# A change to a kernel

A Trainium2 kernel in Tile for eight cores. Each change is traced through the code before it is run; then its result is given, and at the end why.

## The inputs

From the reference program:

~~~python
kernel_name = 'mk_metaformer_d1_conv_nchw256_r4_142b62'
_drawn_inputs = setup_float32
def setup_float32(seed: int=0):
    np.random.seed(seed)
    _w = jnp.asarray
    def _rec_inputs():
        import jax
        import jax.numpy as jnp
        _gk = jax.random.key(0)
        x = -0.0003929 + 0.9999 * jax.random.normal(jax.random.fold_in(_gk, 1), (16, 64, 32, 32), jnp.float32)
        return x
    x = _rec_inputs()
    def _L0_conv_setup():
        import jax, jax.numpy as jnp
        import numpy as np
        from jax import lax
        DN = ('NCHW', 'OHWI', 'NCHW')
        key = jax.random.key(0)
        k1, k2 = jax.random.split(key)
        N, C_IN, H, W, C_OUT, K = (16, 64, 32, 32, 64, 3)
        x = jax.random.normal(k1, (N, C_IN, H, W), dtype=jnp.float32)
        stdv = 1.0 / np.sqrt(C_IN * K * K)
        weight = jax.random.uniform(k2, (C_OUT, K, K, C_IN), dtype=jnp.float32, minval=-stdv, maxval=stdv)
        return {'x': x, 'weight': weight}
    _L0_conv_all = _L0_conv_setup()
    _L0_conv_in = {k: v for k, v in _L0_conv_all.items() if k in ('weight',)}
    del _L0_conv_all
    def _L0_ffn_setup():
        import math
        import jax, jax.numpy as jnp
        import numpy as np
        CAPACITY_FACTOR = 1.25
        TOP_K = 2
        LN_EPS = 1e-05
        def _layer_norm(x, gamma, beta):
            mu = jnp.mean(x, axis=-1, keepdims=True)
            var = jnp.var(x, axis=-1, keepdims=True)
            return (x - mu) * jax.lax.rsqrt(var + LN_EPS) * gamma + beta
        key = jax.random.key(0)
        ks = jax.random.split(key, 4)
        B, S, D, F, E = (8, 1024, 64, 128, 8)
        x = jax.random.normal(ks[0], (B, S, D), dtype=jnp.float32)
        Wr = jax.random.normal(ks[1], (D, E), dtype=jnp.float32) / np.sqrt(D)
        br = jnp.zeros((E,), jnp.float32)
        W1 = jax.random.normal(ks[2], (E, D, F), dtype=jnp.float32) / np.sqrt(D)
        b1 = jnp.zeros((E, F), jnp.float32)
        W2 = jax.random.normal(ks[3], (E, F, D), dtype=jnp.float32) / np.sqrt(F)
        b2 = jnp.zeros((E, D), jnp.float32)
        gamma = jnp.ones((D,), jnp.float32)
        beta = jnp.zeros((D,), jnp.float32)
        return {'x': x, 'Wr': Wr, 'br': br, 'W1': W1, 'b1': b1, 'W2': W2, 'b2': b2, 'gamma': gamma, 'beta': beta}
    _L0_ffn_all = _L0_ffn_setup()
    _L0_ffn_in = {k: v for k, v in _L0_ffn_all.items() if k in ('Wr', 'br', 'W1', 'b1', 'W2', 'b2', 'gamma', 'beta')}
    del _L0_ffn_all
    return {'x': x, 'L0_conv_weight': _L0_conv_in['weight'], 'L0_ffn_Wr': _L0_ffn_in['Wr'], 'L0_ffn_br': _L0_ffn_in['br'], 'L0_ffn_W1': _L0_ffn_in['W1'], 'L0_ffn_b1': _L0_ffn_in['b1'], 'L0_ffn_W2': _L0_ffn_in['W2'], 'L0_ffn_b2': _L0_ffn_in['b2'], 'L0_ffn_gamma': _L0_ffn_in['gamma'], 'L0_ffn_beta': _L0_ffn_in['beta']}
def setup_float32(seed=0):
    import zlib
    import numpy as np
    out = dict(_drawn_inputs(seed))
    spreads = {'L0_ffn_br': (0.0, 0.1),
     'L0_ffn_b1': (0.0, 0.8),
     'L0_ffn_b2': (0.0, 0.8),
     'L0_ffn_gamma': (1.0, 0.6),
     'L0_ffn_beta': (0.0, 0.8)}
    factors = {'L0_ffn_Wr': 8.0}
    for name, (base, spread) in spreads.items():
        noise = np.random.default_rng([zlib.crc32(name.encode()), seed]).standard_normal(out[name].shape)
        drawn = base * np.exp(spread * noise) if base else spread * noise
        out[name] = jnp.asarray(drawn.astype(out[name].dtype))
    for name, factor in factors.items():
        out[name] = (out[name] * factor).astype(out[name].dtype)
    return out
def setup_inputs():
    return {k: jnp.asarray(v).astype(jnp.bfloat16) for k, v in setup_float32(0).items()}
~~~

## The kernel

This version passes the check below.

~~~python
import concourse.bass as bass
import concourse.tile as tile
from concourse import mybir
from concourse.libnrt import PhysicalAddress, get_dma_mask_from_physical, logical_to_physical_core_id
F32 = mybir.dt.float32
BF = mybir.dt.bfloat16
I32 = mybir.dt.int32
U32 = mybir.dt.uint32
ACT = mybir.ActivationFunctionType
ALU = mybir.AluOpType
AX = mybir.AxisListType
ET = mybir.EngineType
GROUPS = [list(range(8))]
WARM = (19, 2, 3, 1)
FILL = 2
EPS_HI = 1.0013580322265625e-05
EPS_LO = 1e-5 - EPS_HI
PIECES = [(0, 0, 256), (0, 256, 256), (1, 0, 256), (1, 256, 256)]
def input_shard_spec():
    return {"x": (("core_a", "core_b", "hbm"), None, None, None)}
def kernel(tc, ins, outs):
    nc = tc.nc
    out = outs[0]
    V, S, P, G = nc.vector, nc.scalar, nc.tensor, nc.gpsimd
    x_d = ins["x"][:, :, :, :].rearrange("n c h w -> (n c) (h w)")
    with tc.sbuf_pool(name="sb", bufs=1) as sb, tc.psum_pool(name="ps", bufs=1) as ps, tc.manual_schedule():
        uid = [0]
        def T(shape, dt, name):
            return sb.tile(shape, dt, name=name, tag=name)
        def PB(shape, dt, bank):
            uid[0] += 1
            return ps.tile(shape, dt, name=f"ps{uid[0]}", tag=f"ps{uid[0]}", offset=2048 * bank)
        half = lambda h: slice(64 * h, 64 * h + 64)
        xs = T([128, 1024], BF, "xs")
        wraw = T([64, 9, 64], BF, "wraw")
        w1z = [T([128, 8, 128], BF, f"w1z{h}") for h in range(2)]
        wr = T([128, 16], BF, "wr")
        gam = T([128, 2], BF, "gam")
        w2 = T([128, 8, 64], BF, "w2")
        b1r = T([8, 128], BF, "b1r")
        b2r = T([8, 64], BF, "b2r")
        br1 = T([1, 8], BF, "br1")
        rwall = T([16, 8], F32, "rwall")
        NP = len(PIECES)
        every = [T([128, 8, n], BF, f"every{k}") for k, (_, _, n) in enumerate(PIECES)]
        mine = [e[:, 0, :] for e in every]
        X0 = 17 * 32
        nc.scalar.dma_start(out=wraw[:], in_=ins["L0_conv_weight"][:, :, :, :].rearrange("o a b i -> o (a b) i"))
        nc.sync.dma_start(out=xs[:, 0:X0], in_=x_d[:, 0:X0])
        nc.sync.dma_start(out=xs[:, X0:1024], in_=x_d[:, X0:1024])
        S.preload_act_table_set("natural_log_exp_and_others")
        warm = T([128, 512], BF, "warm")
        V.memset(warm[:], 0.0)
        V.memset(wr[:], 0.0)
        for h in range(2):
            nc.sync.dma_start(out=wr[half(h), 8 * h:8 * h + 8], in_=ins["L0_ffn_Wr"][:, :])
        nc.sync.dma_start(out=br1[:], in_=ins["L0_ffn_br"][:].unsqueeze(0))
        nc.sync.dma_start(out=w2[:], in_=ins["L0_ffn_W2"][:, :, :].rearrange("e f d -> f e d"))
        nc.sync.dma_start(out=b2r[:], in_=ins["L0_ffn_b2"][:, :])
        nc.sync.dma_start(out=b1r[:], in_=ins["L0_ffn_b1"][:, :])
        for h in range(2):
            nc.sync.dma_start(out=w1z[h][half(h)], in_=ins["L0_ffn_W1"][:, :, :].rearrange("e d f -> d e f"))
        for h in range(2):
            nc.sync.dma_start(out=gam[half(h), 0:1], in_=ins["L0_ffn_gamma"][:].unsqueeze(1))
            nc.sync.dma_start(out=gam[half(h), 1:2], in_=ins["L0_ffn_beta"][:].unsqueeze(1))
        with tc.collective(replica_groups=GROUPS, shared_outs=[rwall[:], *[e[:] for e in every]], sems=1 + 2 * NP) as cc:
            ident = T([128, 128], BF, "ident")
            G.memset(ident[:], 0.0)
            G.affine_select(out=ident[:], in_=ident[:], compare_op=ALU.not_equal, fill=1.0, base=0,
                            pattern=[[-1, 128]], channel_multiplier=1)
            cneg = T([128, 128], BF, "cneg")
            V.memset(cneg[:], 0.0)
            for h in range(2):
                V.memset(cneg[half(h), half(h)], -1.0 / 64)
            bones = T([128, 2], BF, "bones")
            V.memset(bones[:], 0.0)
            for h in range(2):
                V.memset(bones[half(h), h:h + 1], 1.0 / 64)
            onesb = T([1, 512], BF, "onesb")
            V.memset(onesb[:], 1.0)
            eps = T([2, 16], BF, "eps")
            V.memset(eps[:], EPS_LO)
            V.memset(eps[0:1], EPS_HI)
            ones2 = T([2, 128], BF, "ones2")
            V.memset(ones2[:], 1.0)
            capf = T([16, 128], F32, "capf")
            V.memset(capf[:], 1024.0 / 2560.0)
            cm = T([128, 128], BF, "cm")
            V.tensor_tensor(cm[:], cneg[:], ident[:], ALU.add)
            ci = T([64, 2, 2, 64], BF, "ci")
            for k in range(2):
                V.tensor_scalar(ci[:, k, 0], cm[:64, :64], 0.5 - k, None, ALU.mult)
                V.tensor_scalar(ci[:, k, 1], ident[:64, :64], 0.5 - k, None, ALU.mult)
            xb = T([128, 34, 34], BF, "xb")
            xp = T([128, 34, 32], BF, "xp")
            G.memset(xb[:, 0, :], 0.0)
            G.memset(xb[:, 33, :], 0.0)
            G.memset(xb[:, 1:33, 0:1], 0.0)
            G.memset(xb[:, 1:33, 33:34], 0.0)
            G.memset(xp[:, 0, :], 0.0)
            G.memset(xp[:, 33, :], 0.0)
            rr2 = T([128, 2, 18], BF, "rr2")
            G.memset(rr2[:], 0.0)
            id38 = T([128, 128], BF, "id38")
            G.tensor_scalar(id38[:], ident[:], 0.375, None, ALU.mult)
            G.tensor_scalar(wr[:], wr[:], 1.0 / 1024, None, ALU.mult)
            mask = T([2, 2, 8], F32, "mask")
            G.memset(mask[:], 0.5)
            G.affine_select(out=mask[:], in_=mask[:], compare_op=ALU.is_equal, fill=0.0, base=0,
                            pattern=[[-1, 2], [0, 8]], channel_multiplier=1)
            ones2f = T([2, 128], F32, "ones2f")
            G.memset(ones2f[:], 1.0)
            for h in range(2):
                G.memset(w1z[h][half(1 - h)], 0.0)
            b2d = T([8, 2, 64], BF, "b2d")
            for h in range(2):
                G.tensor_copy(b2d[:, h, :], b2r[:])
            w2a = T([128, 8, 32], F32, "w2a")
            G.tensor_tensor(w2a[:], w2[:, :, 0:32], w2[:, :, 32:64], ALU.add)
            n = 16
            while n:
                G.tensor_tensor(w2a[:, :, 0:n], w2a[:, :, 0:n], w2a[:, :, n:2 * n], ALU.add)
                n //= 2
            w2m = T([128, 8], F32, "w2m")
            G.tensor_scalar(w2m[:], w2a[:, :, 0], 1.0 / 64, None, ALU.mult)
            w2c = T([128, 8, 64], BF, "w2c")
            G.tensor_tensor(w2c[:], w2[:], w2m[:].unsqueeze(2).broadcast_to([128, 8, 64]), ALU.subtract)
            gb2 = T([128, 2], F32, "gb2")
            G.tensor_copy(gb2[:], gam[:])
            gamf, betf = gb2[:, 0:1], gb2[:, 1:2]
            wm_ps = PB([128, 512], F32, 7)
            def busy(n, dst, cols=128):
                for _ in range(n):
                    P.matmul(dst[:, 0:cols], warm[:, 0:128], warm[:, 0:cols], start=True, stop=True)
            busy(WARM[0], wm_ps)
            sg = T([64, 12, 64], BF, "sg")
            gp = T([64, 9, 64], BF, "gp")
            sgv = sg[:, 0:9].rearrange("o (a b) i -> o a b i", a=3)
            p1 = T([128, 32, 32], BF, "p1")
            c_ps = [PB([128, 16, 32], F32, 4 + k) for k in range(2)]
            cv = [c[:].rearrange("p a b -> p (a b)") for c in c_ps]
            P.matmul(cv[0], cm[:], xs[:, 0:512], start=True, stop=True)
            P.matmul(cv[1][:, 0:32], cm[:], xs[:, 512:X0], start=True, stop=True)
            busy(WARM[1], wm_ps)
            P.matmul(cv[1][:, 32:512], cm[:], xs[:, X0:1024], start=True, stop=True)
            busy(WARM[2], wm_ps)
            S.activation(sg[:, 0:3], wraw[:, 0:3], ACT.Sign)
            V.tensor_scalar(gp[:, 3:9], wraw[:, 3:9], 0.0, None, ALU.is_gt)
            V.scalar_tensor_tensor(sg[:, 3:9], wraw[:, 3:9], 0.0, gp[:, 3:9], ALU.is_lt, ALU.subtract)
            S.activation(xb[:, 1:17, 1:33], c_ps[0][:], ACT.Sign)
            S.activation(xb[:, 17:18, 1:33], c_ps[1][:, 0:1, :], ACT.Sign)
            V.tensor_tensor(sg[:, 9:12], sgv[:, :, 0], sgv[:, :, 1], ALU.mult)
            V.tensor_tensor(sg[:, 9:12], sg[:, 9:12], sgv[:, :, 2], ALU.mult)
            wtc_ps = [PB([128, 4, 64], F32, b) for b in range(3)]
            wtc = T([128, 12, 64], BF, "wtc")
            wtr = T([128, 12, 64], BF, "wtr")
            def wtrans(dst, which, t):
                for f in range(2):
                    P.matmul(dst[half(f)], sg[:, t], ci[:, 1 if 3 <= t <= 9 else 0, which], start=True, stop=True)
            for t in range(12):
                wtrans(wtc_ps[t // 4][:, t % 4], 0, t)
            for b in range(3):
                S.activation(wtc[:, 4 * b:4 * b + 4], wtc_ps[b][:], ACT.Copy)
            S.activation(xb[:, 18:33, 1:33], c_ps[1][:, 1:16, :], ACT.Sign)
            for a, b in ((0, 17), (17, 32)):
                V.tensor_tensor(p1[:, a:b, :], xb[:, a + 1:b + 1, 0:32], xb[:, a + 1:b + 1, 2:34], ALU.mult)
                V.tensor_tensor(xp[:, a + 1:b + 1, :], p1[:, a:b, :], xb[:, a + 1:b + 1, 1:33], ALU.mult)
            def conv(dst, w, center, q, taps):
                for t in taps:
                    for h in range(2):
                        for f in range(2):
                            r0 = 16 * q + 8 * f
                            if t == 0:
                                lhsT = center[half(h), half(h)]
                                rhs = xs[half(h), r0 * 32:r0 * 32 + 256].rearrange("p (a b) -> p a b", b=32)
                            elif t < 10:
                                kh, kw = divmod(t - 1, 3)
                                lhsT = w[half(h), t - 1, :]
                                rhs = xb[half(h), r0 + kh:r0 + kh + 8, kw:kw + 32]
                            else:
                                lhsT = w[half(h), t - 1, :]
                                rhs = xp[half(h), r0 + t - 10:r0 + t - 2, :]
                            P.matmul(dst[h][half(f)], lhsT, rhs, start=(t == 0), stop=(t == 12), skip_group_check=True)
            c2_ps = [[PB([128, 8, 32], F32, (6 if q == 0 else 4) + h) for h in range(2)] for q in range(2)]
            sm = PB([128, 512], F32, 3)
            v2_ps = [sm[:, 8 * q:8 * q + 8] for q in range(2)]
            g_ps = [PB([128, 64], F32, 6)[:]]
            lgt = PB([128, 24], F32, 7)
            rwb_ps = lgt[:, 0:16]
            ld_ps = lgt[:, 16:24]
            bw_ps = PB([128, 512], F32, 2)
            b_ps = bw_ps[:, 0:24]
            c2b = T([128, 2, 512], BF, "c2b")
            sq2 = T([128, 2, 512], BF, "sq2")
            lv = T([128, 2, 8], F32, "lv")
            gb = T([128, 2, 8, 8], BF, "gb")
            xt = T([128, 2, 512], BF, "xt")
            def add_eps(dst):
                P.matmul(dst, ones2[:], eps[:, 0:dst.shape[1]], start=True, stop=False, skip_group_check=True)
            def variance(dst, blocks):
                for j, b in enumerate(blocks):
                    P.matmul(dst[:, 2 * j:2 * j + 2], b, bones[:], start=False, stop=True, skip_group_check=True)
            def evac(q):
                src = [c2_ps[q][i][:].rearrange("p a b -> p (a b)") for i in range(2)]
                cs = slice(q * 256, q * 256 + 256)
                S.activation(sq2[:, 0, cs], src[0], ACT.Square)
                V.tensor_copy(c2b[:, 1, cs], src[1])
                S.activation(c2b[:, 0, cs], src[0], ACT.Copy)
                V.tensor_tensor(sq2[:, 1, cs], c2b[:, 1, cs], c2b[:, 1, cs], ALU.mult)
            def blocks(q):
                return [(h, q * 256 + b * 128) for h in range(2) for b in range(2)]
            def var2(q):
                variance(v2_ps[q], [sq2[:, h, c:c + 128] for h, c in blocks(q)])
            def rstd2(q):
                S.activation(rr2[:, q].rearrange("p (h c) -> p h c", h=2)[:, :, 0:8:2], lv[:, q].rearrange("p (h c) -> p h c", h=2), ACT.Exp, scale=-0.5)
            def router(q):
                for j, (h, c) in enumerate(blocks(q)):
                    P.matmul(g_ps[q][:, 16 * j:16 * j + 16], c2b[:, h, c:c + 128], wr[:], start=True, stop=True, skip_group_check=True)
                V.tensor_copy(gb[:, q].rearrange("p a b -> p (a b)"), g_ps[q])
            def logits(q):
                if q == 0:
                    P.matmul(lg_ps, onesb[:, 0:2], br1[:], start=True, stop=False, skip_group_check=True)
                for j in range(8):
                    h, b = divmod(j, 4)
                    c = 8 * h + 2 * b
                    P.matmul(lg_ps, rr2[:, q, c:c + 2], gb[:, q, j, :], start=False, stop=(q == 1 and j == 7), skip_group_check=True)
            b1T = T([128, 8], F32, "b1T")
            b2T = T([128, 8], BF, "b2T")
            b2c = T([128, 8], F32, "b2c")
            conv(c2_ps[0], wtc, cm, 0, range(13))
            evac(0)
            add_eps(sm[:, 0:16])
            conv(c2_ps[1], wtc, cm, 1, range(13))
            var2(0)
            evac(1)
            S.activation(lv[:, 0], v2_ps[0], ACT.Ln)
            rstd2(0)
            router(0)
            lg_ps = PB([2, 8], F32, 4)[:]
            g_ps.append(PB([128, 64], F32, 5)[:])
            wtr_ps = [PB([128, n, 64], F32, b) for n, b in ((8, 0), (4, 1))]
            for t in range(12):
                wtrans(wtr_ps[0][:, t] if t < 8 else wtr_ps[1][:, t - 8], 1, t)
            router(1)
            var2(1)
            S.activation(lv[:, 1], v2_ps[1], ACT.Ln)
            rstd2(1)
            logits(0)
            V.tensor_copy(wtr[:, 0:8], wtr_ps[0][:])
            S.activation(wtr[:, 8:12], wtr_ps[1][:], ACT.Copy)
            P.matmul(b_ps[:, 0:8], b1r[:], ident[:8, :8], start=True, stop=True, skip_group_check=True)
            P.matmul(b_ps[:, 8:16], b2d[:].rearrange("e h d -> e (h d)"), ident[:8, :8], start=True, stop=True, skip_group_check=True)
            S.activation(b1T[:], b_ps[:, 0:8], ACT.Copy)
            S.activation(b2T[:], b_ps[:, 8:16], ACT.Copy)
            logits(1)
            x2_ps = [PB([128, 2, 8, 32], F32, h) for h in range(2)]
            x2v = [[x2_ps[h][:, q] for h in range(2)] for q in range(2)]
            m2 = T([2, 1], F32, "m2")
            e2 = T([2, 8], F32, "e2")
            s2 = T([2, 1], F32, "s2")
            q2 = T([2, 1], F32, "q2")
            rw2 = T([2, 8], F32, "rw2")
            V.tensor_reduce(m2[:], lg_ps, AX.X, ALU.max, negate=True)
            S.activation(e2[:], lg_ps, ACT.Exp, bias=m2[:], accum_out=s2[:])
            V.reciprocal(q2[:], s2[:])
            V.tensor_scalar(rw2[:], e2[:], q2[:], None, ALU.mult)
            inc = cc.remote_dma_broadcast_einops(rwall[:], rw2[:], remote_sem=cc.sems[0], repeat="R p f -> S (R p) f")
            rwd = T([2, 2, 8], F32, "rwd")
            V.tensor_tensor(rwd[:], mask[:], rw2[:].unsqueeze(1).broadcast_to([2, 2, 8]), ALU.mult)
            def bcast(dst, cols, idn):
                for i, c in enumerate(cols):
                    b, f = divmod(i, 2)
                    P.matmul(dst[half(f), b * 128:(b + 1) * 128], c.broadcast_to([128, 64]), idn[:], start=True, stop=True)
            conv(x2v[0], wtr, ident, 0, range(2))
            P.matmul(b_ps[:, 16:24], cm[:], b2T[:], start=True, stop=True, skip_group_check=True)
            S.activation(b2c[:], b_ps[:, 16:24], ACT.Copy)
            conv(x2v[0], wtr, ident, 0, range(2, 7))
            rb_ps = [PB([128, 512], F32, b) for b in (4, 5)]
            for h in range(2):
                bcast(rb_ps[h][:], [rr2[:, q, 9 * h + 2 * b:9 * h + 2 * b + 1] for q in range(2) for b in range(4)], ident)
                V.tensor_tensor(xt[:, h], c2b[:, h], rb_ps[h][:], ALU.mult)
            conv(x2v[0], wtr, ident, 0, range(7, 8))
            S.preload_act_table(ACT.Gelu)
            cc.wait_inc(cc.sems[0], inc, acquire=[rwall[:]])
            P.matmul(rwb_ps, ones2f[:], rwd[:].rearrange("p a b -> p (a b)"), start=True, stop=True, skip_group_check=True)
            P.matmul(ld_ps, capf[:], rwall[:], start=True, stop=True, skip_group_check=True)
            conv(x2v[0], wtr, ident, 0, range(8, 13))
            conv(x2v[1], wtr, ident, 1, range(4))
            rc = T([128, 8], F32, "rc")
            V.reciprocal(rc[:], ld_ps)
            z = T([128, 2, 8], F32, "z")
            V.scalar_tensor_tensor(z[:], rc[:].unsqueeze(1).broadcast_to([128, 2, 8]), 1.0, rwb_ps.rearrange("p (a b) -> p a b", a=2), ALU.min, ALU.mult)
            m8 = T([128, 2, 8], F32, "m8")
            ix = T([128, 2, 8], U32, "ix")
            regs = {}
            for h in range(2):
                V.max(m8[:, h], z[:, h])
            V.max_index(ix[:, 0], m8[:, 0], z[:, 0])
            V.max_index(ix[:, 1], m8[:, 1], z[:, 1])
            t8 = T([128, 2, 8], F32, "t8")
            for h in range(2):
                S.activation(t8[:, h], m8[:, h], ACT.Tanh, bias=m8[:, h, 0:1], scale=-1.0)
            def load_regs(h, engine):
                _, vals = nc.values_load_multi_w_load_instructions(
                    ix[0:1, h, 0:2], engines={engine}, min_val=0, max_val=7,
                    skip_runtime_bounds_check_because="max_index over 8 values gives 0..7")
                regs[engine, h] = vals
            load_regs(0, ET.DVE)
            load_regs(1, ET.Pool)
            nt = T([128, 2, 8], F32, "nt")
            rn = T([128, 2, 8], F32, "rn")
            e8 = T([128, 2, 8], F32, "e8")
            s8 = T([128, 2], F32, "s8")
            q8 = T([128, 2], F32, "q8")
            dp = T([128, 2], F32, "dp")
            th = T([128, 2], F32, "th")
            tw = T([128, 2, 2], F32, "tw")
            w2s = T([128, 2, 2, 64], BF, "w2s")
            b2s = T([128, 2], F32, "b2s")
            b2t = T([128, 2], F32, "b2t")
            b2u = T([128, 2], F32, "b2u")
            hb = [[T([128, 2, n], BF, f"hb{k}_{s}") for s in range(2)] for k, (_, _, n) in enumerate(PIECES)]
            sq3 = [T([128, n], BF, f"sqc{k}") for k, (_, _, n) in enumerate(PIECES)]
            u = [T([128, n], BF, f"u{k}") for k, (_, _, n) in enumerate(PIECES)]
            ny = T([128, NP, 8], F32, "ny")
            na = T([128, NP, 8], F32, "na")
            nw = T([128, NP, 8], F32, "nw")
            r3 = T([128, NP, 8], BF, "r3")
            yb = [PB([128, 512], F32, b) for b in (2, 3, 7, 2)]
            y_ps = [b[:, 0:256] for b in yb]
            rb = yb[:2]
            r = []
            h_ps = {}
            def mm1(k, s):
                h, c0, n = PIECES[k]
                h_ps[k, s] = PB([128, 2, 256], F32, (4, 5, 6)[(2 * k + s) % 3])
                for f in range(2):
                    P.matmul(h_ps[k, s][:, f, 0:n], w1z[f][:, bass.ds(regs[ET.PE, h][s], 1), :].rearrange("p a f -> p (a f)"),
                             xt[:, h, c0:c0 + n], start=True, stop=True)
            def gelu(k, s):
                h, c0, n = PIECES[k]
                S.activation(hb[k][s][:], h_ps[k, s][:, :, 0:n], ACT.Gelu, bias=b1T[:, bass.ds(regs[ET.Activation, h][s], 1)])
            def mm2i(k):
                h, c0, n = PIECES[k]
                P.matmul(y_ps[k], ident[:], xt[:, h, c0:c0 + n], start=True, stop=False, skip_group_check=True)
            def mm2(k, s):
                h, c0, n = PIECES[k]
                for f in range(2):
                    P.matmul(y_ps[k][half(f), :], w2s[:, h, s, :], hb[k][s][:, f, :], start=False, stop=(s == 1), skip_group_check=True)
            def bank3(k):
                if k == 2:
                    rb.append(PB([128, 512], F32, 6))
                elif k == 3:
                    rb.append(PB([128, 512], F32, 4))
                r.append(rstd(k))
            def eps3(k):
                add_eps(rb[k][:, 256:260])
            def square(k):
                h, c0, n = PIECES[k]
                S.activation(sq3[k][:], y_ps[k], ACT.Square, bias=b2s[:, h:h + 1])
            def var3(k):
                variance(rb[k][:, 256:264], [sq3[k][:, b:b + 128] for b in range(0, PIECES[k][2], 128)])
            def rstd(k):
                w = 2 * (PIECES[k][2] // 128)
                v, y, a, ww = rb[k][:, 256:256 + w], ny[:, k, 0:w], na[:, k, 0:w], nw[:, k, 0:w]
                steps = [
                    lambda: V.tensor_scalar(y.bitcast(I32), v.bitcast(I32), -0.5, float(0x5F3759DF), ALU.mult, ALU.add),
                    lambda: V.tensor_tensor(a, y, y, ALU.mult),
                    lambda: V.tensor_tensor(ww, a, v, ALU.mult),
                    lambda: V.scalar_tensor_tensor(a, ww, -10.0 / 3, ww, ALU.add, ALU.mult),
                    lambda: V.scalar_tensor_tensor(r3[:, k, 0:w], a, 5.0, y, ALU.add, ALU.mult),
                ]
                def run(n):
                    for _ in range(n):
                        steps.pop(0)()
                return run
            def bc3(k):
                bcast(rb[k][:, 256:512], [r3[:, k, j:j + 1] for j in range(4)], id38)
            def evac3(k, E):
                h, c0, n = PIECES[k]
                if E is S:
                    S.activation(u[k][:], y_ps[k], ACT.Identity, bias=b2g[:, h:h + 1], scale=gamf)
                    return
                V.scalar_tensor_tensor(u[k][:], y_ps[k], b2s[:, h:h + 1], gamf.broadcast_to([128, n]), ALU.add, ALU.mult)
            def scale3(k):
                V.tensor_tensor(u[k][:], u[k][:], rb[k][:, 256:512], ALU.mult)
            def add3(k):
                h, c0, n = PIECES[k]
                x2 = x2_ps[h][:].rearrange("p q a b -> p (q a b)")[:, c0:c0 + n]
                V.scalar_tensor_tensor(mine[k], u[k][:], betf, x2, ALU.add, ALU.add)
            b2g = T([128, 2], F32, "b2g")
            def weights(h):
                E, et = (V, ET.DVE) if h == 0 else (G, ET.Pool)
                for i in range(2):
                    E.tensor_scalar(w2s[:, h, i, :], w2c[:, bass.ds(regs[et, h][i], 1), :].rearrange("p a d -> p (a d)"),
                                    tw[:, h, i:i + 1], None, ALU.mult)
                for i, dst in enumerate((b2t, b2u)):
                    E.tensor_tensor(dst[:, h:h + 1], b2c[:, bass.ds(regs[et, h][i], 1)], tw[:, h, i:i + 1], ALU.mult)
                E.tensor_tensor(b2s[:, h:h + 1], b2t[:, h:h + 1], b2u[:, h:h + 1], ALU.add)
                E.tensor_tensor(b2g[:, h:h + 1], b2s[:, h:h + 1], gamf, ALU.mult)
            for h in range(2):
                V.tensor_scalar(nt[:, h], t8[:, h], 1.0, None, ALU.add)
            for h in range(2):
                V.reciprocal(rn[:, h], nt[:, h])
            for h in range(2):
                V.tensor_tensor_reduce(e8[:, h], rn[:, h], rn[:, h], 1.0, -8.0, ALU.add, ALU.add, s8[:, h:h + 1])
            for h in range(2):
                V.reciprocal(q8[:, h:h + 1], s8[:, h:h + 1])
            for h in range(2):
                V.scalar_tensor_tensor(dp[:, h:h + 1], rn[:, h, 1:2], -1.0, q8[:, h:h + 1], ALU.add, ALU.mult)
            def top2(h):
                S.activation(th[:, h:h + 1], dp[:, h:h + 1], ACT.Tanh)
            def top2w(h):
                for i in range(2):
                    V.tensor_scalar(tw[:, h, i:i + 1], th[:, h:h + 1], i - 0.5, 0.5, ALU.mult, ALU.add)
            mm2i(1)
            mm2i(2)
            load_regs(0, ET.PE)
            load_regs(0, ET.Activation)
            mm1(0, 0)
            mm1(0, 1)
            gelu(0, 0)
            mm1(1, 0)
            mm2i(0)
            conv(x2v[1], wtr, ident, 1, range(4, 7))
            top2(0)
            gelu(0, 1)
            top2w(0)
            mm1(1, 1)
            load_regs(1, ET.PE)
            weights(0)
            gelu(1, 0)
            mm1(2, 0)
            mm2(0, 0)
            load_regs(1, ET.Activation)
            gelu(1, 1)
            mm2(0, 1)
            bank3(0)
            eps3(0)
            mm2(1, 0)
            square(0)
            mm2(1, 1)
            top2(1)
            bank3(1)
            eps3(1)
            var3(0)
            square(1)
            top2w(1)
            conv(x2v[1], wtr, ident, 1, range(7, 10))
            r[0](1)
            r[0](1)
            weights(1)
            gelu(2, 0)
            evac3(0, V)
            var3(1)
            mm1(2, 1)
            r[0](1)
            mm1(3, 0)
            r[1](1)
            r[0](1)
            gelu(2, 1)
            r[1](1)
            mm1(3, 1)
            r[0](1)
            r[1](1)
            evac3(1, V)
            bc3(0)
            gelu(3, 0)
            mm2(2, 0)
            r[1](1)
            mm2(2, 1)
            scale3(0)
            conv(x2v[1], wtr, ident, 1, range(10, 13))
            r[1](1)
            square(2)
            add3(0)
            gelu(3, 1)
            bc3(1)
            bank3(2)
            eps3(2)
            bank3(3)
            eps3(3)
            scale3(1)
            var3(2)
            mm2i(3)
            mm2(3, 0)
            r[2](1)
            mm2(3, 1)
            r[2](1)
            add3(1)
            square(3)
            r[2](1)
            evac3(2, S)
            r[2](1)
            var3(3)
            r[2](1)
            r[3](1)
            evac3(3, S)
            bc3(2)
            r[3](1)
            r[3](1)
            scale3(2)
            r[3](1)
            add3(2)
            r[3](1)
            bc3(3)
            scale3(3)
            add3(3)
            od = out[:, :, :, :].rearrange("(r n) c (q f h) w -> n q f c r (h w)", r=8, q=2, f=2)
            for arm in tc.SwitchCoreId([ET.Pool, ET.SP], n=512):
                rank = arm.logical % 8
                root = logical_to_physical_core_id(arm.logical - rank, arm.node_id_4, trn_type="TRN2")
                pa = PhysicalAddress.from_phys(root)
                me = arm.pa.phys
                if rank:
                    for k in range(NP):
                        for f in range(2):
                            cc.remote_dma(every[k][half(f), rank, :], every[k][half(f), 0, :], remote_sem=cc.sems[1 + 2 * k + f],
                                          pid=pa.pnc, routing_id=pa.rid, dma_engine_mask=get_dma_mask_from_physical(me, root))
                else:
                    srcs = [logical_to_physical_core_id(arm.logical + j, arm.node_id_4, trn_type="TRN2") for j in range(1, 8)]
                    inc = sum(bin(get_dma_mask_from_physical(q, me)).count("1") for q in srcs)
                    def store(k, r0, r1, fs):
                        h, c0, n = PIECES[k]
                        for f in fs:
                            nc.sync.dma_start(out=od[h, c0 // 256, f, :, r0:r1, :], in_=every[k][half(f), r0:r1, :])
                    store(0, 0, 1, range(2))
                    for k in range(NP):
                        for f in range(2):
                            cc.wait_inc(cc.sems[1 + 2 * k + f], inc, acquire=[every[k][half(f), 1:8]])
                            store(k, 0 if k else 1, 8, [f])
~~~

## The check

Each version is built for the chip and then run in the instruction-level simulator with its race detector on. The run must end, and the outputs must be finite and agree with the reference within bounds. A version can fail by a data race, a semaphore race, a deadlock, NaN or inf, wrong values, a read of memory that it has not written, or a refusal by the build. The simulator fills memory that was never written with NaN and refuses most reads of bytes that still belong to an earlier tile. Tile gives a tile its slot at its first write; tiles of one tag take their slots in the order in which the code first writes them, while other ready work may be reordered; a deadlock over slots is found when the kernel is built.

## Change 1, to the kernel above

~~~diff
--- before.py
+++ after.py
@@ -415,16 +415,16 @@
                     V.tensor_scalar(tw[:, h, i:i + 1], th[:, h:h + 1], i - 0.5, 0.5, ALU.mult, ALU.add)
             mm2i(1)
             mm2i(2)
+            mm2i(0)
             load_regs(0, ET.PE)
             load_regs(0, ET.Activation)
             mm1(0, 0)
             mm1(0, 1)
             gelu(0, 0)
-            mm1(1, 0)
-            mm2i(0)
             conv(x2v[1], wtr, ident, 1, range(4, 7))
             top2(0)
             gelu(0, 1)
+            mm1(1, 0)
             top2w(0)
             mm1(1, 1)
             load_regs(1, ET.PE)
@@ -435,67 +435,66 @@
             load_regs(1, ET.Activation)
             gelu(1, 1)
             mm2(0, 1)
+            mm1(2, 1)
+            square(0)
+            mm2(1, 0)
+            mm2(1, 1)
+            top2(1)
+            gelu(2, 0)
+            bank3(1)
+            eps3(1)
             bank3(0)
             eps3(0)
-            mm2(1, 0)
-            square(0)
-            mm2(1, 1)
-            top2(1)
-            bank3(1)
-            eps3(1)
+            top2w(1)
             var3(0)
-            square(1)
-            top2w(1)
             conv(x2v[1], wtr, ident, 1, range(7, 10))
             r[0](1)
-            r[0](1)
+            evac3(0, V)
             weights(1)
-            gelu(2, 0)
-            evac3(0, V)
-            var3(1)
-            mm1(2, 1)
-            r[0](1)
-            mm1(3, 0)
-            r[1](1)
+            square(1)
+            mm1(3, 1)
             r[0](1)
             gelu(2, 1)
-            r[1](1)
-            mm1(3, 1)
+            r[0](1)
+            var3(1)
+            mm1(3, 0)
             r[0](1)
             r[1](1)
+            gelu(3, 1)
+            r[0](1)
+            r[1](1)
+            mm2(2, 0)
             evac3(1, V)
             bc3(0)
-            gelu(3, 0)
-            mm2(2, 0)
+            mm2(2, 1)
             r[1](1)
-            mm2(2, 1)
             scale3(0)
             conv(x2v[1], wtr, ident, 1, range(10, 13))
+            square(2)
             r[1](1)
-            square(2)
-            add3(0)
-            gelu(3, 1)
-            bc3(1)
+            gelu(3, 0)
             bank3(2)
             eps3(2)
+            r[1](1)
+            add3(0)
+            var3(2)
+            mm2i(3)
+            bc3(1)
+            r[2](1)
+            evac3(2, S)
+            r[2](1)
+            mm2(3, 0)
+            scale3(1)
+            mm2(3, 1)
             bank3(3)
             eps3(3)
-            scale3(1)
-            var3(2)
-            mm2i(3)
-            mm2(3, 0)
             r[2](1)
-            mm2(3, 1)
-            r[2](1)
+            square(3)
             add3(1)
-            square(3)
-            r[2](1)
-            evac3(2, S)
             r[2](1)
             var3(3)
             r[2](1)
             r[3](1)
-            evac3(3, S)
             bc3(2)
             r[3](1)
             r[3](1)
@@ -503,6 +502,7 @@
             r[3](1)
             add3(2)
             r[3](1)
+            evac3(3, V)
             bc3(3)
             scale3(3)
             add3(3)
~~~

### Trace

1. Hunks, in order.
 - Hunk 1: `mm2i(0)` (bank 2, `yb[0]`) moves ahead of `load_regs(0, ET.PE)`; `mm1(1, 0)` (bank 6) moves behind `gelu(0, 1)`.
 - Hunk 2, first part: `mm1(2, 1)` (bank 6) and `gelu(2, 0)` (bank 5) move up. `square(0)` goes ahead of `eps3(0)`. The pair `bank3(1)`, `eps3(1)` goes ahead of `bank3(0)`, `eps3(0)`; this touches the list `r` and banks 3 and 2.
 - Hunk 2, middle: `square(1)`, `mm1(3, 1)`, `mm1(3, 0)`, `var3(1)`, both piece 3 gelus and the `r[0]`/`r[1]` steps are interleaved anew.
 - Hunk 2, end: `bank3(2)`, `eps3(2)`, `bank3(3)`, `eps3(3)`, `mm2i(3)`, `square(3)`, `evac3(2, S)` are reordered.
 - Hunk 3: `evac3(3, S)` becomes `evac3(3, V)`, just before `bc3(3)`.

2. Does early `mm2i(0)` collide on bank 2? The earlier tile there is `bw_ps`; its last reader, `S.activation(b2c[:], b_ps[:, 16:24], ACT.Copy)`, is issued well before. The Trainium skill's PSUM page says a `first_mm` clears the written-bits of the whole bank in its quadrants. Between `mm2i(0)` and `mm2(0, 1)` the starts fall on banks 4, 5, 6 only, and conv taps 4 to 9 go to banks 0 and 1 with `start=(t == 0)` false. The partial sum survives.

3. Do the `h_ps` banks rotate safely? The index `(4, 5, 6)[(2 * k + s) % 3]` gives:
 - bank 4: (0,0), (1,1), (3,0), then `rb[3]`;
 - bank 5: (0,1), (2,0), (3,1);
 - bank 6: (1,0), (2,1), then `rb[2]`.
 
 New order on bank 4: `gelu(0, 0)` before `mm1(1, 1)`, `gelu(1, 1)` before `mm1(3, 0)`, `gelu(3, 0)` before `eps3(3)`. On bank 5: `gelu(0, 1)` before `mm1(2, 0)`, `gelu(2, 0)` before `mm1(3, 1)`. On bank 6: `gelu(1, 0)` before `mm1(2, 1)`, `gelu(2, 1)` before `eps3(2)`. Each reader is issued before the next owner, so no cycle arises here.

4. Registers: `mm1(2, 0)` follows `load_regs(1, ET.PE)`, and `gelu(2, 0)` follows `load_regs(1, ET.Activation)`. Each is loaded before use.

5. Does `eps3` cut an open sum? `eps3(0)` starts bank 2 after `mm2(0, 1)`, and `eps3(1)` starts bank 3 after `mm2(1, 1)`. Both y sums are closed by then. `square(0)` reads bank 2 and `eps3(0)` then writes it; both are the same tile `yb[0]`, which Tile orders.

6. What does swapping `bank3(1)` and `bank3(0)` do? The body ends in `r.append(rstd(k))`, so a list position is call order, not `k`. For k of 0 or 1 neither branch appends to `rb`, so `rb[0]` and `rb[1]` keep their meaning. After the change `r[0]` is `rstd(1)` and `r[1]` is `rstd(0)`. The later calls 2 and 3 stay in order.

7. Run `r[0]`, now piece 1. Its first three calls (after the conv of taps 7 to 9, after `mm1(3, 1)`, after `gelu(2, 1)`) all precede `var3(1)`. Step 1 reads `rb[1][:, 256:260]` holding only epsilon from `eps3(1)`. Step 3, `V.tensor_tensor(ww, a, v, ALU.mult)`, also sees epsilon only. Piece 1 would get about 1/sqrt(1e-5) times a constant: finite but wrong.

8. Run `r[1]`, now piece 0. Calls before `bc3(0)`: one after the fourth `r[0](1)`, one after `gelu(3, 1)` and the fifth `r[0](1)`. That is two of five steps: the seed and `a = y*y`. The write `r3[:, k, 0:w]` with k = 0 is the fifth step; the third comes after `mm2(2, 1)`, the fourth after `square(2)`, the fifth after `eps3(2)`.

9. What does `bc3(0)` read? Its operands are `r3[:, 0, j:j + 1]`, j = 0..3. The only earlier write to `r3` is the fifth `r[0](1)`, which writes `r3[:, 1, 0:4]`. Tag `r3` has its own slot and nothing clears it, so columns 0..3 of piece 0 still hold the NaN fill. The tile itself was already first written, so it owns its slot and no older tile's bytes are involved.

10. The matmul of that NaN column against `id38` puts NaN in all of `rb[0][:, 256:512]`, since NaN times 0 is NaN. Then `scale3(0)` multiplies it into `u[0]`, `add3(0)` into `mine[0]`, and it reaches the output. The late fifth step only adds a write after the read, which Tile orders.

11. Remaining places: `mm2i(3)` takes bank 2 after `scale3(0)`, the last reader of `rb[0]`. `evac3(3, V)` reads `y_ps[3]` with `b2s` before `scale3(3)`; its operands are legal for VectorE.

12. Weighing: the swapped list makes piece 1's statistics wrong and, on every schedule, lets `bc3(0)` consume unwritten `r3` columns. The unwritten read shows itself as NaN from the fill in the matmul result, ahead of any value comparison. The forecast is failure by NaN, with a report as an unwritten read the nearest alternative.

Verdict before the run: it produces NaN or inf (chance of passing: 2 in 100).

### Result

The version read memory that it had not written, or went out of bounds.

~~~text
concourse.bass_interp.WorkerFailure: Worker process crashed during simulation: 1 (exit code 1), 2 (exit code 1), 3 (exit code 1), 4 (exit code 1), 5 (exit code 1), 6 (exit code 1), 7 (exit code 1), 8 (exit code 1)
Worker 1 raised RuntimeError: Attempt to read data for sbuf tensor r3_645 (id: 97) accessed memory that's uninitialized
(The other workers' errors are in this exception's `raised`, and on stderr.)
~~~

## Trying a fix

Steps 6, 8 and 9 found this fault. The unwritten sbuf tensor r3_645 is tile r3: bc3(0) reads its piece 0 columns before r[1] writes them. A repair can append rstd(0) before rstd(1), which also cures step 7; the eps3 order can stay.

~~~diff
--- before.py
+++ after.py
@@ -442,7 +442,7 @@
             top2(1)
             gelu(2, 0)
+            bank3(0)
+            eps3(1)
             bank3(1)
-            eps3(1)
-            bank3(0)
             eps3(0)
             top2w(1)
~~~

r[0] is piece 0 again: all five steps follow var3(0) and precede bc3(0). r[1] has five between var3(1) and bc3(1). For pieces 0 and 1, bank3 only appends to r, and eps3 uses rb entries that already exist. No tile or space is added. The remaining risk is a second fault in the reordered banks, first hidden by the crash, but their readers all precede the next owners. Chance of passing: 95 in 100.

The patched version passed the check.

The run confirms that with `bank3(0)` called first the patched version passes every part of the check; it was not run on a chip. The patch cures the fault, adds no ordering, and gives up only the append order: `eps3(1)` still precedes `eps3(0)`. No other `bank3` call needs mending, because `bank3(2)` already precedes `bank3(3)`. The rest of the change, in all three hunks, passed together; no run tested any part of it alone.

## Why change 1 failed

The deciding rule, write before read, comes from the message; the order comes from the code. The kernel before the change called `bank3(0)` first, so each position in `r` held the steps of the piece with that number, and each piece's fifth step came before its `bc3`.

The fault would also be there on a chip: the code makes `bc3(0)` use whatever bytes are in SBUF, and piece 1's seed uses epsilon alone.

The trace in hindsight. The forecast named the wrong kind of failure, though its cause was right. Steps 6, 8 and 9 decided it.

Steps 10 and 12 are false in "puts NaN in all of `rb[0][:, 256:512]`" and "shows itself as NaN from the fill": the read itself is refused, so no matmul result appears and, against step 10's next sentence, no NaN reaches `u[0]`, `mine[0]` or the output.

Step 2 is false in "conv taps 4 to 9": between `mm2i(0)` and `mm2(0, 1)` only taps 4 to 6 run; `range(7, 10)` comes after `var3(0)`. Its conclusion holds.

Step 7's second fault, the early piece 1 seed, is absent from the patched version, where `r[1]` starts after `var3(1)`. That pass also supports the bank checks of steps 2, 3, 5 and 11 in the simulator.

To carry over. When a change reorders calls that append to a list later indexed by a fixed number, work out which object each index now names, then check that each of that object's steps falls after the writes it reads and before the first consumer of its result.
